# A change to a kernel

A Trainium2 kernel in raw Bass for eight cores. Each change is traced through the code before it is run; then its result is given, and at the end why.

## The inputs

From the reference program:

~~~python
kernel_name = 'mk_decoder_preln_d2_seqx_r8_a4bdd4'
~~~

The reference program's inputs, by name, type and shape, before any split over the cores:

~~~text
x: float32 [128, 64, 128]
ctx_1024: float32 [128, 64, 128]
mask_BxSxS2_ff0: float32 [128, 64, 64]
L0_attn_Wq: float32 [128, 128]
L0_attn_bq: float32 [128]
L0_attn_Wk: float32 [128, 128]
L0_attn_bk: float32 [128]
L0_attn_Wv: float32 [128, 128]
L0_attn_bv: float32 [128]
L0_attn_Wo: float32 [128, 128]
L0_attn_bo: float32 [128]
L0_attn_phase: float32 [16, 3]
L0_attn_threshold: float32 []
L0_attn_temperature: float32 []
L0_ffn_gate_w: float32 [8, 128]
L0_ffn_gate_b: float32 [8]
L0_ffn_w1: float32 [8, 256, 128]
L0_ffn_b1: float32 [8, 256]
L0_ffn_w3: float32 [8, 256, 128]
L0_ffn_b3: float32 [8, 256]
L0_ffn_w2: float32 [8, 128, 128]
L0_ffn_b2: float32 [8, 128]
L0_ffn_sw1: float32 [256, 128]
L0_ffn_sb1: float32 [256]
L0_ffn_sw3: float32 [256, 128]
L0_ffn_sb3: float32 [256]
L0_ffn_sw2: float32 [128, 128]
L0_ffn_sb2: float32 [128]
L1_attn_basis_w: float32 [64, 128]
L1_attn_core: float32 [64, 64]
L1_attn_head_residual: float32 [16, 64, 64]
L1_attn_v_w: float32 [128, 128]
L1_attn_v_b: float32 [128]
L1_attn_o_w: float32 [128, 128]
L1_attn_o_b: float32 [128]
L1_xattn_ln_g: float32 [128]
L1_xattn_ln_b: float32 [128]
L1_xattn_cln_g: float32 [128]
L1_xattn_cln_b: float32 [128]
L1_xattn_Wq: float32 [128, 1024]
L1_xattn_Wkv: float32 [128, 128]
L1_xattn_Wout: float32 [1024, 128]
L1_xattn_W1: float32 [128, 1024]
L1_xattn_W2: float32 [512, 128]
L1_ffn_w12: float32 [8, 512, 128]
L1_ffn_w3: float32 [8, 128, 256]
L1_ffn_gate_w: float32 [8, 128]
~~~

## The kernel

This version passes the check below. Parts that the changes do not touch are left out, as marked.

~~~python
import math
from contextlib import ExitStack, contextmanager
import concourse.bass as bass
from concourse import mybir
F32 = mybir.dt.float32
F32R = mybir.dt.float32r
ALU = mybir.AluOpType
ACT = mybir.ActivationFunctionType
AX = mybir.AxisListType
CORES = 8
WHOLE_BATCH, S, D = 128, 64, 128
B = WHOLE_BATCH // CORES
TOK = B * S
P = 128
TILE = 2 * S
NT = TOK // TILE
ST = 512
JT = ST // TILE
H = 16
HD = D // H
HK = H * S
# ... lines 22 to 25 left out
def apart(eng, sem):
    eng.sem_inc(sem, 1)
# ... lines 28 to 41 left out
        def sb(part, shape, dtype=F32):
            return ctx.enter_context(nc.sbuf_tensor(f"{name}_{part}", shape, dtype))
# ... lines 44 to 54 left out
    def then(instruction, before=False):
# ... lines 56 to 67 left out
def each(ticks, fn, later=0):
    return [(tick + later, 1, lambda _, k=k: fn(k)) for k, tick in enumerate(ticks)]
# ... lines 70 to 74 left out
def layer_norm(sb, sems, name, n, twice=False):
# ... lines 76 to 78 left out
    stats_done, moments_done, inverting, shift_done, power_set, apart_dve, apart_pool = sems(*(
# ... lines 80 to 131 left out
def first_layer(nc, io, kept, early):
    with phase(nc, "one") as (sb, ps, sem, sems, open_block):
        HP, W = H // 2, HD + 1
        E, EX, Y, R, RING, UP_RING = 8, 9, 10, 3, 5, 6
# ... lines 136 to 139 left out
        ident, wq, wk, wv, wo = (project_w[:, n * P:(n + 1) * P] for n in range(5))
        bq, bk, bv = (project_w[:, 5 * P + n:5 * P + n + 1] for n in range(3))
        head_mask = project_w[:, 5 * P + 3:5 * P + 3 + HP]
        x, q_all, vblock, scored, e, bias = kept.x, early.q_all, early.vblock, early.scored, early.e, early.bias
# ... lines 144 to 164 left out
        inv_t, bound, least, warm = (sb(n, [P, 1]) for n in ("inv_t", "bound", "least", "warm"))
        bv_wide, brow, bo = sb("bv_wide", [P, P]), sb("brow", [P, D]), project_w[:, 5 * P + 3 + HP:5 * P + 3 + HP + D]
        r_memory = sb("r_memory", [P, 2 * ST])
# ... lines 168 to 174 stand in the diff
        up_b, down_b = sb("up_b", [P, EX, 4]), sb("down_b", [P, D])
        not_first = sb("not_first", [P, JT * E])
        xnT, xnT_high, xnT_low = kept.xnT, kept.xnT_high, kept.xnT_low
        LR = S
        core, core_t = (kept.latent_w[:, n * LR:(n + 1) * LR] for n in range(2))
        heads = kept.latent_w[:, 2 * LR:].rearrange("r (h s) -> r h s", s=LR)
        basis_t = kept.weights[:, SECOND_W[0]:sum(SECOND_W[:2])]
# ... lines 182 to 184 left out
        cw = sb("cw", [P, NT, EX])
        bank = ps("bank", [P, 8, ST])
        S_BANK, PT_BANK, O_BANK, T_BANK, Q_BANK, K_BANK = 0, 2, 4, 5, 6, 7
        Y_BANK, R_BANK = Q_BANK, K_BANK
        H_BANK, EXPERT_BANK, FRONT_BANK, C_BANK = 0, 5, 7, O_BANK
        s_ps = bank[:, S_BANK:S_BANK + 2, :].rearrange("p b t -> p (b t)")
        pt_ps = bank[:, PT_BANK:PT_BANK + 2, :].rearrange("p b t -> p (b t)")
# ... lines 192 to 198 left out
        up_in = [sem(f"up_in{g}") for g in range(EX // R)]
        step, angles_done, sines, cleared = sems("step", "angles_done", "sines", "cleared")
        warm_set, warmed, bound_ready, factors_ready, mask_done, mask_parted_high, mask_parted_low, xn_dve = sems(
# ... lines 202 to 215 left out
        up_high_ready, up_low_ready, h_done, first_ready, product_ready, gate_clamped, linear_clamped, gated_ready, hidden_ready, expert_done, weighed_ready, added = sems(
# ... lines 217 to 222 left out
        apart_pool, apart_dve, same_set = sems("apart_pool", "apart_dve", "same_set")
# ... lines 224 to 227 left out
        scale = HD ** -0.5
        BODY, LATER, ADD_LATER = 10, 3, 4
        LOGITS = (BODY, BODY + 5)
        MIX = (BODY + 4, BODY + EX + 4)
        BY_DVE, BY_ACT, BY_POOL = (range(0, 4), range(0, 1)), (range(4, 5), range(1, 5)), (range(5, HP), range(5, HP))
        COMBINE, NEXT, ASK = 2, BODY + EX + ADD_LATER, BODY + 2 * EX
# ... lines 234 to 238 left out
        late = lambda tick, fn: ((tick, JT + 1, fn), (tick + JT + 2, NT - JT - 1, lambda k: fn(JT + 1 + k)))
# ... lines 240 to 243 left out
        def output_of(m):
            s, ei = divmod(m, EX)
# ... lines 246 to 255 left out
        def _(sp):
# ... lines 257 to 261 left out
            sp.dma_start(kept.latent_w[:, :], io["latent_w"][:, :]).then_inc(latent_in, 16)
# ... lines 263 to 268 left out
            for g in range(EX // R):
                if g >= UP_RING // R:
                    sp.wait_ge(up_low_ready, (g + 1) * R - UP_RING)
                at = g * R % UP_RING
                sp.dma_start(up[:, at:at + R, :, :], io["up0"][:, g * R:(g + 1) * R, :, :]).then_inc(up_in[g], 16)
# ... lines 274 to 277 left out
            sp.dma_start(kept.weights[:, :], io["second_w"][:, :]).then_inc(next_in, 16)
        @block.gpsimd
        def _(pool):
# ... lines 281 to 287 left out
                last = pool.memset(vblock[c * S:(c + 1) * S, :, :, c * W + HD:c * W + W], 1.0)
            last.then_inc(cleared, 1)
            pool.wait_ge(cleared, 2)
# ... lines 291 to 297 stand in the diff
                apart(pool, apart_pool)
                for h in BY_POOL[s]:
                    last = pool.tensor_scalar(kblock[:, h, half(s)], k_all[:, half(s)], head_mask[:, h:h + 1], 0.0, ALU.mult, ALU.add)
                last.then_inc(spread_pool, 1)
            def bias_rows(s):
                pool.wait_ge(brow_ready, 1)
                apart(pool, apart_pool)
                pool.wait_ge(xn_ready, s + 1)
                apart(pool, apart_pool)
                if s == 0:
                    pool.wait_ge(xn_dve, 1)
                    apart(pool, apart_pool)
                rows = x[:, s * JT:(s + 1) * JT, :]
                pool.tensor_tensor(rows, rows, brow[:, None, :].broadcast_to([P, JT, D]), ALU.add).then_inc(rows_biased, 1)
            def part_rows(i):
                pool.wait_ge(front_high, i + 1)
                apart(pool, apart_pool)
                pool.wait_ge(front_ready, i + 1)
# ... lines 316 to 322 stand in the diff
                    wait(pool, added, n)
                    rows = x[:, (n // Y) * JT:(n // Y + 1) * JT, :]
                    pool.tensor_tensor(rows, weighed[:, n % RING], rows, ALU.add).then_inc(added, 1)
            sums = kept.sums[:, :].rearrange("p (h s) -> p h s", s=LR)
            mean, by_half = kept.mean[:, :], lambda hf: heads[:, hf * HP:(hf + 1) * HP, :]
            COMBINED = (
# ... lines 329 to 332 left out
                (lambda: pool.tensor_tensor(core, core, core_t, ALU.add),
                 lambda: pool.tensor_scalar(core, core, 0.5, 0.0, ALU.mult, ALU.add),
                 lambda: pool.tensor_tensor(core, core, mean, ALU.subtract),
                 lambda: pool.tensor_scalar(core, core, 1.0 / H, 0.0, ALU.mult, ALU.add)),
                (lambda: pool.tensor_tensor(heads, heads, core[:, None, :].broadcast_to([P, H, LR]), ALU.add),))
            def combine(k):
                at = sum(len(steps) for steps in COMBINED[:k])
                if k == 0:
                    pool.wait_ge(latent_in, 16)
                for n, step_of in enumerate(COMBINED[k]):
                    if at + n:
                        pool.wait_ge(latent_step, at + n)
                    step_of().then_inc(latent_step, 1)
            spread_keys(0)
            at_ticks(pool, (6 + JT - 1, 1, lambda _: part_rows(JT - 1)), (5, NT, lambda i: expert_invert(pool, i)),
# ... lines 348 to 354 stand in the diff
            def mask_sums():
                pe.wait_ge(factors_ready, 1)
                for hf in range(2):
                    for c in range(2):
                        rows = slice(hf * S, hf * S + TERMS)
                        last = pe.matmul(s_ps[c * S:(c + 1) * S, hf * ST:(hf + 1) * ST], of_query[rows, :],
                                         factors[rows, :, :].rearrange("p h s -> p (h s)"), start=True, stop=True, tile_position=(hf * S, c * S))
                last.then_inc(mask_done, 1)
            def turn_rows(s):
# ... lines 364 to 367 left out
                for j in range(JT):
                    last = pe.transpose(bank[:, T_BANK, j * P:(j + 1) * P], xn0[:, s * JT + j, :], ident)
# ... lines 370 to 377 left out
            def project_values(s):
                for b in range(B // 2):
                    for c in range(2):
                        last = pe.matmul(bank[c * S:(c + 1) * S, PT_BANK + s, b * S:(b + 1) * S],
                                         xnT0[:, s, b * S:(b + 1) * S], by_pair(wv)[:, :, c, :], start=True, stop=True, tile_position=(0, c * S))
                last.then_inc(v_done, 1)
            def scores(i):
                if i % JT == 0:
                    s = i // JT
                    pe.wait_ge(q_ready, s + 1)
                    for spread in (spread_dve, spread_act, spread_pool):
                        pe.wait_ge(spread, s + 1)
                if i == 0:
                    pe.wait_ge(sines, 2)
                if i == 0:
                    pe.wait_ge(same_set, 1)
                wait(pe, shifted_ready, i)
                for b in range(2):
                    at = slice(i * TILE + b * S, i * TILE + (b + 1) * S)
                    for hf in range(2):
                        rows = slice(hf * S, (hf + 1) * S)
                        last = pe.matmul(s_ps[b * S:(b + 1) * S, hf * ST:(hf + 1) * ST], q_all[rows, at],
                                         kblock[rows, :, at], start=True, stop=False, tile_position=(hf * S, b * S))
                if i == 0:
# ... lines 402 to 409 stand in the diff
                    pe.matmul(bank[:, into, :], kept.same[:, :], kept.same[:, None, :].broadcast_to([P, 4, P]), start=True, stop=True)
            def busy_after_scores(_):
                pe.wait_ge(shifted_ready, NT)
                stay_busy(S_BANK, 4)
            def turn_weights(i):
# ... lines 415 to 418 left out
                for g in range(HP):
                    last = pe.transpose(pt_ps[:, g * P:(g + 1) * P], e[:, i % 2, g * P:(g + 1) * P], ident)
# ... lines 421 to 443 left out
            def turn_outputs(i):
# ... lines 445 to 447 left out
                pe.transpose(bank[:, T_BANK, i % JT * P:(i % JT + 1) * P], ao[:, i, :], ident).then_inc(ao_done, 1)
# ... lines 449 to 454 left out
            def turn_front(i):
# ... lines 456 to 460 left out
                pe.transpose(bank[:, FRONT_BANK, i % JT * P:(i % JT + 1) * P], xn[:, i % 2, :], ident).then_inc(front_done, 1)
# ... lines 462 to 475 left out
            def hidden_products(m):
                s, ei = divmod(m, EX)
                if ei == 0:
                    pe.wait_ge(front_low, (s + 1) * JT)
                if s == 0:
                    pe.wait_ge(up_low_ready, ei + 1)
# ... lines 482 to 484 left out
                for b in range(4):
                    if b % 2 == 0:
                        wait(pe, first_ready, 2 * m + b // 2 - 1)
# ... lines 488 to 524 left out
            def ask(k):
                if k == 0:
                    pe.wait_ge(latent_step, LATENT_STEPS)
                    pe.wait_ge(next_keys, 1)
                    pe.wait_ge(first_ready, 4 * EX)
                    pe.wait_ge(product_ready, 4 * EX)
# ... lines 531 to 533 left out
                for hf in range(2):
                    n, at = 2 * k + hf, slice(hf * S, (hf + 1) * S)
                    for c in range(2):
                        last = pe.matmul(bank[c * S:(c + 1) * S, H_BANK + n % 4, :], heads[at, n + c * HP, :], kept.keys[at, half(0)],
                                         start=True, stop=True, tile_position=(hf * S, c * S))
                last.then_inc(ask_done, 1)
            mask_sums()
            pe.wait_ge(project_in, 16)
# ... lines 542 to 548 stand in the diff
                     (3, JT, turn_outputs), (1, NT, turn_weights), (3 + JT, JT, lambda k: turn_outputs(JT + k)),
                     (3, NT, project_outputs), (2, NT, weigh_values), *late(6, turn_front), (2, 2, turn_context),
                     *each(LOGITS[1:], lambda _: gate_logits(1)), *each(MIX, turn_mix),
                     (NEXT + 3, 1, turn_next), (NEXT + 4, 1, keys_next),
                     (BODY + LATER, 2 * EX - 1, outputs), (ASK + 1, 1, lambda _: outputs(2 * EX - 1)),
                     (ASK, 2, lambda k: [ask(2 * k + n) for n in range(2)]), (NT, BODY - NT, busy_after_scores))
            pe.wait_ge(c_ready, 2)
            stay_busy(C_BANK, 8)
        @block.vector
        def _(dve):
# ... lines 559 to 564 left out
            def reduce_angles():
# ... lines 566 to 569 left out
                then(dve.tensor_tensor(angles[:, :, :], phases, quarters[:, :, None].broadcast_to([P, 2, HH]), ALU.add))
                then(dve.tensor_scalar(turns[:, :, :], angles[:, :, :], 1 / (2 * math.pi), MAGIC, ALU.mult, ALU.add))
                then(dve.tensor_scalar(turns[:, :, :], turns[:, :, :], MAGIC, None, ALU.subtract))
# ... lines 573 to 577 left out
            def mask_factors():
                dve.wait_ge(sines, 1)
                then(dve.tensor_tensor(pair[:, :], angles[:, 0, :], angles[:, 1, :], ALU.mult))
                dve.tensor_tensor(factors, of_key[:, None, :].broadcast_to([P, HH, S]), pair[:, :, None].broadcast_to([P, HH, S]),
                                  ALU.mult).then_inc(factors_ready, 1)
            def temperature():
                then(dve.tensor_scalar(inv_t[:, :], tmp, 1e-6, None, ALU.add))
                then(dve.reciprocal(inv_t[:, :], inv_t[:, :]))
# ... lines 586 to 592 stand in the diff
                dve.tensor_scalar(k_all[:, half(s)], bank[:, K_BANK, :], bk, None, ALU.add).then_inc(k_ready, 1)
            def spread_keys(s):
                dve.wait_ge(k_ready, s + 1)
                for h in BY_DVE[s]:
                    last = dve.tensor_scalar(kblock[:, h, half(s)], k_all[:, half(s)], head_mask[:, h:h + 1], None, ALU.mult)
                last.then_inc(spread_dve, 1)
            def shift(i):
                dve.wait_ge(s_done, i + 1)
                dve.tensor_reduce(top[:, i % 2, :], by_head(s_ps), axis=AX.X, op=ALU.max).then_inc(topped, 1)
                dve.wait_ge(topped, i + 1)
                wait(dve, e_ready, i - 1)
                dve.tensor_tensor(by_head(scored[:, i % 2, :]), by_head(s_ps), top[:, i % 2, :, None].broadcast_to([P, H, S]), ALU.subtract)\
                    .then_inc(shifted_ready, 1)
            def normalise(i):
# ... lines 607 to 609 left out
                dve.tensor_tensor(ao[:, i, :].rearrange("p (h d) -> p h d", d=HD), o_ps[:, :, 0:HD],
                                  inv[:, i % 2, :, None].broadcast_to([P, H, HD]), ALU.mult).then_inc(out_ready, 1)
            def bias_row(_):
                dve.wait_ge(brow_done, 1)
                dve.tensor_tensor(brow[:, :], bank[:, O_BANK, 0:D], bo, ALU.add).then_inc(brow_ready, 1)
# ... lines 615 to 623 stand in the diff
                dve.tensor_tensor(row(i), bank[:, Y_BANK, i % JT * P:(i % JT + 1) * P], row(i), ALU.add).then_inc(x1_ready, 1)
                dve.wait_ge(x1_ready, i + 1)
                cross_measure(dve, row, i)
# ... lines 627 to 669 left out
            def products(m):
                ei = m % EX
                for hf in range(2):
                    dve.wait_ge(first_ready, 2 * m + hf + 1)
# ... lines 674 to 699 left out
            def queries_next(n):
                dve.wait_ge(ask_done, n // 2 + 1)
                dve.tensor_scalar(kept.qT[:, n * ST:(n + 1) * ST], bank[:, H_BANK + n % 4, :], LR ** -0.5, None, ALU.mult).then_inc(ask_dve, 1)
# ... lines 703 to 712 left out
            dve.tensor_scalar(bqs[:, :], bq, scale, None, ALU.mult).then_inc(bias_scaled, 1)
            dve.wait_ge(x_in[1], 16)
            norm_measure(dve, row, 1)
            dve.tensor_copy(bv_wide[:, :], bv.broadcast_to([P, P])).then_inc(wide_ready, 1)
            keys(0)
# ... lines 718 to 728 stand in the diff
        def _(act):
            row = lambda t: x[:, t, :]
            def normalise(s):
# ... lines 732 to 735 left out
            def normalise_front(i):
                wait(act, front_done, i - 1)
                expert_apply(act, lambda t: xn[:, t % 2, :], row, i, rows_ready)
            def evacuate_rows(s):
                act.wait_ge(t_done, s + 1)
                act.activation(xnT0[:, s, :], bank[:, T_BANK, :], ACT.Copy).then_inc(xnT_ready, 1)
# ... lines 742 to 744 left out
            def queries(s):
                act.wait_ge(bias_scaled, 1)
                act.wait_ge(q_done, s + 1)
                act.activation(q_all[:, half(s)], bank[:, Q_BANK, :], ACT.Identity, bias=bqs[:, 0:1], scale=scale).then_inc(q_ready, 1)
            def values(s):
                act.wait_ge(cleared, 2)
                act.wait_ge(v_done, s + 1)
                for c in range(2):
                    into, products = values_of(s, c)
                    last = act.activation(into, products, ACT.Copy)
                last.then_inc(values_ready, 1)
            def spread_keys(s):
                act.wait_ge(k_ready, s + 1)
                for h in BY_ACT[s]:
                    last = act.activation(kblock[:, h, half(s)], k_all[:, half(s)], ACT.Copy, scale=head_mask[:, h:h + 1])
                last.then_inc(spread_act, 1)
            def keys(s):
                act.wait_ge(k_done, s + 1)
                act.activation(k_all[:, half(s)], bank[:, K_BANK, :], ACT.Identity, bias=bk).then_inc(k_ready, 1)
            def mask_sigmoids():
                act.wait_ge(mask_done, 1)
                act.wait_ge(bound_ready, 1)
                act.activation(bias[:, :], s_ps, ACT.Sigmoid, bias=bound[:, 0:1], scale=inv_t[:, 0:1]).then_inc(sines, 1)
            def mask_logarithms():
                act.wait_ge(sines, 2)
# ... lines 770 to 776 stand in the diff
                act.activation(e[:, i % 2, :], scored[:, i % 2, :], ACT.Exp).then_inc(e_ready, 1)
            def evacuate_weights(i):
                act.wait_ge(pt_done, i + 1)
                wait(act, o_done, i - 1)
                act.activation(pt[:, i % 2, :], pt_ps, ACT.Copy).then_inc(pt_ready, 1)
            def square_context(s):
                act.wait_ge(ctx_in, 2 * 16)
                act.activation(r[:, s, :], r[:, s, :], ACT.Square).then_inc(squared, 1)
            def evacuate_context(s):
                act.wait_ge(r_done, s + 1)
                act.activation(rT[:, s * JT:(s + 1) * JT, :].rearrange("p t d -> p (t d)"), bank[:, R_BANK, :], ACT.Copy)\
                    .then_inc(rT_ready, 1)
            def evacuate_outputs(i):
                act.wait_ge(ao_done, i + 1)
                act.activation(aoT[:, tile(i)], bank[:, T_BANK, i % JT * P:(i % JT + 1) * P], ACT.Copy).then_inc(aoT_ready, 1)
            def front(i):
                act.wait_ge(front_done, i + 1)
                turned = bank[:, FRONT_BANK, i % JT * P:(i % JT + 1) * P]
                act.activation(xnT_high[:, tile(i)], turned, ACT.Copy).then_inc(front_high, 1)
                act.activation(xnT[:, tile(i)], turned, ACT.Copy).then_inc(front_ready, 1)
            def part_up(ei):
                act.wait_ge(up_in[ei // R], 16)
                act.activation(up_high[:, ei].rearrange("p b f -> p (b f)"), up[:, ei % UP_RING].rearrange("p b f -> p (b f)"), ACT.Copy)\
                    .then_inc(up_high_ready, 1)
            def route_exponentials(s):
                act.wait_ge(route, s * ROUTE + EXP_INPUT)
                act.activation(ex[:, :, :], shifted[:, :, :], ACT.Exp).then_inc(exped, 1)
            def evacuate_mix(s):
                act.wait_ge(c_done, s + 1)
                wait(act, expert_done, (s - 1) * Y + BIASED + 1)
                act.activation(cwT[0:EX, :], bank[0:EX, C_BANK, :], ACT.Copy, scale=ALPHA).then_inc(c_ready, 1)
            def body(m):
                ei = m % EX
                act.wait_ge(moe_in, 5 * 16)
                for hf in range(2):
                    act.wait_ge(h_done, 4 * m + 2 * hf + 1)
                    wait(act, product_ready, 2 * (m - R) + hf + 1)
                    act.activation(first[:, m % R, hf, :], bank[:, H_BANK + 2 * hf, :], ACT.Identity,
                                   bias=up_b[:, ei, 2 * hf:2 * hf + 1]).then_inc(first_ready, 1)
                if m:
                    gate(m - 1)
            def gate(m):
                act.wait_ge(gate_clamped, m + 1)
                wait(act, hidden_ready, m - R + 1)
                act.activation(gated[:, m % R, :], prod[:, m % R, 0, :], ACT.Silu, scale=ALPHA).then_inc(gated_ready, 1)
            def weigh(m):
                for n in outputs_with(m):
# ... lines 824 to 831 left out
                    else:
                        for j in range(JT):
                            last = act.activation(weighed[:, n % RING, j, :], product[:, j, :], ACT.Copy,
                                                  scale=cw[:, s * JT + j, y:y + 1])
# ... lines 836 to 838 left out
            def evacuate_next(_):
# ... lines 840 to 842 left out
                act.activation(xnT[:, half(0)], bank[:, NEXT_BANK, :], ACT.Copy).then_inc(next_rows, 1)
            def evacuate_keys(_):
                act.wait_ge(next_keys_done, 1)
                act.activation(kept.keys[:, half(0)], bank[:, NEXT_BANK, :], ACT.Copy).then_inc(next_keys, 1)
            def queries_next(n):
                act.wait_ge(ask_done, n // 2 + 1)
                act.activation(kept.qT[:, n * ST:(n + 1) * ST], bank[:, H_BANK + n % 4, :], ACT.Copy, scale=LR ** -0.5).then_inc(ask_act, 1)
# ... lines 850 to 859 left out
            queries(0)
            spread_keys(0)
            part_mask()
# ... lines 863 to 873 stand in the diff
    with phase(nc, "two") as (sb, ps, sem, sems, open_block):
        HP, W, KV, C, E = H // 2, HD + 1, 64, 4, 8
        RING, UP_RING, UP_GROUP = 3, 4, 2
        x, xn, xnT, xnT_high, xnT_low = kept.x, kept.xn, kept.xnT, kept.xnT_high, kept.xnT_low
        ident, basis_t, wv, wo, wkv, bo, bv, gain, offset, cgain, coffset = (
            kept.weights[:, sum(SECOND_W[:n]):sum(SECOND_W[:n + 1])] for n in range(len(SECOND_W)))
        bv_wide, brow, warm = sb("bv_wide", [P, P]), sb("brow", [P, D]), sb("warm", [P, 1])
        w_high, w_low, keys_all = kept.w_high, kept.w_low, kept.keys
        heads = kept.latent_w[:, 2 * S:].rearrange("r (h s) -> r h s", s=S)
        query_memory = kept.qT
        qT = carve(query_memory, 0, 2, HP, ST)
        first, hidden = carve(query_memory, 0, RING, 2, ST), carve(query_memory, RING * 2 * ST, RING, 2, ST)
        scored, e = (sb(n, [P, 2, HK]) for n in ("scored", "e"))
        top, total, inv = (sb(n, [P, 2, H]) for n in ("top", "total", "inv"))
        with ExitStack() as latent_only:
            early = lambda part, shape: latent_only.enter_context(nc.sbuf_tensor(f"two_{part}", shape, F32))
            vblock = early("vblock", [P, B, HP, 2 * W])
            causal, pt, wq = early("causal", [P, HK]), early("pt", [P, 2, HK]), early("wq", [P, HP, P])
        up_high, up_low = (sb(n, [P, E, 4, P], F32R) for n in ("up_high", "up_low"))
        ptx = sb("ptx", [P, 2, HP, TILE])
        ao_memory = sb("ao_memory", [P, 2 * TOK])
        ao, aoT, up = carve(ao_memory, 0, NT, D), carve(ao_memory, TOK, TOK), carve(ao_memory, 0, UP_RING, 4, P)
# ... lines 896 to 913 left out
        S_BANK, PT_BANK, O_BANK, T_BANK, CONTEXT_BANK, YX_BANK, FRONT_BANK = 0, 2, 4, 5, 6, 6, 7
        FEED_BANKS, DOWN_BANK, H_BANK, EXPERT_BANK, LOGIT_BANK = (2, 4, 2, 4, 0, 0, 0, 0), (4, 0), 0, 4, (5, 6)
        s_ps, pt_ps = two_banks(S_BANK), two_banks(PT_BANK)
# ... lines 917 to 944 left out
        rows_ready, last_done, last_high, last_ready, last_low, logits_done, route, exped, cw_ready, up_high_ready, \
            up_low_ready, h_done, first_ready, hidden_ready, expert_done, added = sems(
                "rows_ready", "last_done", "last_high", "last_ready", "last_low", "logits_done", "route", "exped", "cw_ready",
                "up_high_ready", "up_low_ready", "h_done", "first_ready", "hidden_ready", "expert_done", "added")
        apart_pool, apart_dve = sems("apart_pool", "apart_dve")
# ... lines 950 to 952 left out
        WIDE, BODY, LATER = 11, 22, 2
        ASK = (((2, range(0, 4)), (3, range(4, HP))), ((8, range(HP, HP + 2)), (9, range(HP + 2, HP + 4)), (10, range(HP + 4, 2 * HP))),
# ... lines 955 to 957 left out
        LOGITS = (BODY + 1, BODY + 5)
# ... lines 959 to 970 left out
        ASK_BANKS = (5, 6, 7, 5, 6, 7, 5, 6) + (0, 1, 0, 1, 2, 3, 0, 1) + (5, 6, 7, 5, 6, 7, 5, 6)
# ... lines 972 to 974 left out
        def query_of(n):
            s, k = (n // HP + 1) % 2, n % HP
            scale, product = KV ** -0.5, bank[:, ASK_BANKS[n], :]
# ... lines 978 to 1003 left out
        def _(sp):
# ... lines 1005 to 1012 left out
            for g in range(E // UP_GROUP):
                if g >= UP_RING // UP_GROUP:
                    sp.wait_ge(up_low_ready, (g + 1) * UP_GROUP - UP_RING)
                at = g * UP_GROUP % UP_RING
                sp.dma_start(up[:, at:at + UP_GROUP], io["up1"][:, g * UP_GROUP:(g + 1) * UP_GROUP, :, :]).then_inc(up_in[g], 16)
# ... lines 1018 to 1026 left out
        def _(pool):
# ... lines 1028 to 1040 left out
            def shift(i):
                pool.wait_ge(topped, i + 1)
                apart(pool, apart_pool)
                pool.tensor_tensor(by_head(scored[:, i % 2, :]), by_head(scored[:, i % 2, :]), wide(top[:, i % 2, :]),
                                   ALU.subtract).then_inc(shifted_ready, 1)
# ... lines 1046 to 1053 left out
            def part_front(i, high, ready, low):
# ... lines 1055 to 1058 left out
                pool.tensor_tensor(xnT_low[:, tile(i)], xnT[:, tile(i)], xnT_high[:, tile(i)].bitcast(F32), ALU.subtract).then_inc(low, 1)
            part_last = lambda i: part_front(i, last_high, last_ready, last_low)
            def shift_wide(i):
                pool.wait_ge(topx, i + 1)
                apart(pool, apart_pool)
                pool.tensor_tensor(by_head(scored[:, i % 2, :]), by_head(scored[:, i % 2, :]), wide(top[:, i % 2, :]),
                                   ALU.subtract).then_inc(shiftx_ready, 1)
# ... lines 1066 to 1076 left out
        def _(pe):
            def stay_busy(into, count):
                for _ in range(count):
                    pe.matmul(bank[:, into, :], kept.same[:, :], kept.same[:, None, :].broadcast_to([P, 4, P]), start=True, stop=True)
# ... lines 1081 to 1162 left out
            def turn_outputs(i):
# ... lines 1164 to 1167 left out
                pe.transpose(bank[:, T_BANK, of_half(i)], ao[:, i, :], ident).then_inc(ao_done, 1)
            def project_outputs(i):
                pe.wait_ge(aoT_ready, i + 1)
                pe.matmul(bank[:, T_BANK, of_half(i)], aoT[:, tile(i)], wo, start=True, stop=True).then_inc(y_done, 1)
# ... lines 1172 to 1192 left out
            def turn_again(i):
# ... lines 1194 to 1198 left out
                pe.transpose(bank[:, FRONT_BANK, of_half(i)], xn[:, i, :], ident).then_inc(front_done, 1)
# ... lines 1200 to 1262 left out
            def turn_last(i):
# ... lines 1264 to 1268 left out
                pe.transpose(bank[:, FRONT_BANK, of_half(i)], xn[:, i, :], ident).then_inc(last_done, 1)
# ... lines 1270 to 1276 left out
            def hidden_products(m):
                s, ei = divmod(m, E)
                if ei == 0:
                    pe.wait_ge(last_low, (s + 1) * JT)
                if s == 0:
                    pe.wait_ge(up_low_ready, ei + 1)
# ... lines 1283 to 1285 left out
                for b in range(4):
                    if b % 2 == 0:
                        wait(pe, first_ready, 2 * m + b // 2 - 1)
# ... lines 1289 to 1316 left out
        def _(dve):
            row = lambda t: x[:, t, :]
            def part_weights(_):
                dve.wait_ge(w_parted_high, 1)
                dve.tensor_tensor(w_low[:, :, :].rearrange("p g c -> p (g c)"), wq[:, :, :].rearrange("p g c -> p (g c)"),
                                  w_high[:, :, :].rearrange("p g c -> p (g c)").bitcast(F32), ALU.subtract).then_inc(w_parted_low, 1)
            def values(s):
                dve.wait_ge(v_done, s + 1)
                into, products = values_of(s, 0)
                dve.tensor_copy(into, products).then_inc(v_dve, 1)
            def queries(n):
                dve.wait_ge(q_done, n + 1)
                if n >= HP and n % HP < 2:
                    dve.wait_ge(s_done, n // HP * JT)
                into, products, scale, _ = query_of(n)
                dve.tensor_scalar(into, products, scale, None, ALU.mult).then_inc(q_dve, 1)
            def add_bias(i):
# ... lines 1334 to 1337 left out
                dve.tensor_tensor(scored[:, i % 2, :], s_ps, causal[:, :], ALU.add).then_inc(added_bias, 1)
                dve.wait_ge(added_bias, i + 1)
                dve.tensor_reduce(top[:, i % 2, :], by_head(scored[:, i % 2, :]), axis=AX.X, op=ALU.max).then_inc(topped, 1)
            def normalise(i):
# ... lines 1342 to 1344 left out
                dve.tensor_tensor(ao[:, i, :].rearrange("p (h d) -> p h d", d=HD), o_ps[:, :, 0:HD],
                                  inv[:, i % 2, :, None].broadcast_to([P, H, HD]), ALU.mult).then_inc(out_ready, 1)
# ... lines 1347 to 1349 left out
            def residual(i):
                dve.wait_ge(y_done, i + 1)
                dve.wait_ge(rows_biased, i // JT + 1)
                dve.tensor_tensor(row(i), bank[:, T_BANK, of_half(i)], row(i), ALU.add).then_inc(x4_ready, 1)
# ... lines 1354 to 1360 left out
            def part_w1(_):
                dve.wait_ge(w1_high_ready, 1)
                dve.tensor_tensor(w1_low[:, :], w1, w1_high[:, :].bitcast(F32), ALU.subtract).then_inc(w1_low_ready, 1)
# ... lines 1364 to 1407 left out
            def part_up(ei):
                if ei == 0:
                    early_used(dve)
                dve.wait_ge(up_high_ready, ei + 1)
                dve.tensor_tensor(up_low[:, ei], up[:, ei % UP_RING], up_high[:, ei].bitcast(F32), ALU.subtract).then_inc(up_low_ready, 1)
# ... lines 1413 to 1441 left out
            def products(m):
                for hf in range(2):
                    dve.wait_ge(first_ready, 2 * m + hf + 1)
# ... lines 1445 to 1448 left out
            def add(m):
                s, ei = divmod(m, E)
# ... lines 1451 to 1462 left out
            dve.tensor_copy(bv_wide[:, :], bv.broadcast_to([P, P])).then_inc(wide_ready, 1)
# ... lines 1464 to 1471 left out
        def _(act):
# ... lines 1473 to 1481 left out
            def evacuate_rows(_):
                act.wait_ge(t_done, 1)
                act.activation(xnT[:, half(1)], bank[:, T_BANK, :], ACT.Copy).then_inc(row_ready, 1)
# ... lines 1485 to 1488 left out
            def keys(_):
                act.wait_ge(k_done, 1)
                act.activation(keys_all[:, half(1)], bank[:, O_BANK, :], ACT.Copy).then_inc(k_ready, 1)
            def values(s):
                act.wait_ge(v_done, s + 1)
                into, products = values_of(s, 1)
                act.activation(into, products, ACT.Copy).then_inc(v_act, 1)
            def queries(n):
                act.wait_ge(q_done, n + 1)
                if n >= HP and n % HP < 2:
                    act.wait_ge(s_done, n // HP * JT)
                into, products, scale, _ = query_of(n)
                act.activation(into, products, ACT.Copy, scale=scale).then_inc(q_act, 1)
            def exponentials(i):
# ... lines 1503 to 1505 left out
            def evacuate_weights(i):
                act.wait_ge(pt_done, i + 1)
                wait(act, o_done, i - 1)
                act.activation(pt[:, i % 2, :], pt_ps, ACT.Copy).then_inc(pt_ready, 1)
            def evacuate_outputs(i):
                act.wait_ge(ao_done, i + 1)
                act.activation(aoT[:, tile(i)], bank[:, T_BANK, of_half(i)], ACT.Copy).then_inc(aoT_ready, 1)
            def evacuate_context(s):
                act.wait_ge(c_done, s + 1)
                act.activation(cnT[:, half(s)], bank[:, CONTEXT_BANK, :], ACT.Identity, bias=coffset, scale=cgain).then_inc(c_ready, 1)
            def context_keys(s):
                act.wait_ge(kx_done, s + 1)
                act.activation(context_k[:, half(s)], bank[:, CONTEXT_BANK, :], ACT.Copy).then_inc(kx_ready, 1)
# ... lines 1519 to 1522 left out
            def front(i):
# ... lines 1524 to 1528 left out
                act.activation(xnT_high[:, tile(i)], turned, ACT.Identity, bias=offset, scale=gain).then_inc(front_high, 1)
                act.activation(xnT[:, tile(i)], turned, ACT.Identity, bias=offset, scale=gain).then_inc(front_ready, 1)
            def last_front(i):
# ... lines 1532 to 1536 left out
                act.activation(xnT_high[:, tile(i)], turned, ACT.Copy).then_inc(last_high, 1)
                act.activation(xnT[:, tile(i)], turned, ACT.Copy).then_inc(last_ready, 1)
            def part_w1(_):
                act.wait_ge(feed_in, 2 * 16)
                act.activation(w1_high[:, :], w1, ACT.Copy).then_inc(w1_high_ready, 1)
            def tangents(n):
                act.wait_ge(feed_done, 2 * n + 1)
                wait(act, feed_ready, n - 1)
                act.activation(gated[:, n % 2, :], bank[:, FEED_BANKS[n], :], ACT.Tanh, scale=0.5).then_inc(tangents_ready, 1)
# ... lines 1546 to 1551 left out
            def evacuate_wide(i):
# ... lines 1553 to 1556 left out
                act.activation(ptx[:, i % 2], pt_ps.rearrange("p (g t) -> p g t", t=TILE), ACT.Copy).then_inc(ptx_ready, 1)
            def outputs_wide(i):
# ... lines 1559 to 1562 left out
                act.activation(oT.rearrange("p g b s -> p b g s"), bank[:, O_BANK:O_BANK + 2, :].rearrange("p b (g s) -> p b g s", s=S),
                               ACT.Copy).then_inc(oT_ready, 1)
            def part_up(ei):
                act.wait_ge(up_in[ei // UP_GROUP], 16)
                act.activation(up_high[:, ei].rearrange("p b f -> p (b f)"), up[:, ei % UP_RING].rearrange("p b f -> p (b f)"), ACT.Copy)\
                    .then_inc(up_high_ready, 1)
            def route_exponentials(s):
                act.wait_ge(route, s * ROUTE + EXP_INPUT)
                act.activation(ex[:, :, :], shifted[:, :, :], ACT.Tanh, scale=0.5).then_inc(exped, 1)
            def body(m):
                for hf in range(2):
# ... lines 1574 to 1577 left out
                    act.activation(first[:, m % RING, hf, :], bank[:, H_BANK + 2 * hf, :], ACT.Silu).then_inc(first_ready, 1)
# ... lines 1579 to 1592 left out
def build(nc, io):
    io["stored_out"] = [nc.alloc_semaphore(name=f"out_stored{u}") for u in range(2)]
    with ExitStack() as whole:
        def keep(part, shape, dtype=F32):
            return whole.enter_context(nc.sbuf_tensor(f"kept_{part}", shape, dtype))
        kept, early = Buffers(), Buffers()
        kept.x, kept.xnT = keep("x", [P, NT, D]), keep("xnT", [P, TOK])
        kept.xnT_high, kept.xnT_low = (keep(n, [P, TOK], F32R) for n in ("xnT_high", "xnT_low"))
        kept.latent_w, kept.mean, kept.sums = (keep(n, [P, w]) for n, w in (("latent_w", 2 * S + H * S), ("mean", S), ("sums", H * S // 2)))
        kept.same = keep("same", [P, P], F32R)
# ... lines 1603 to 1608 left out
        kept.qT, kept.xn, kept.keys = keep("qT", [P, 2 * H // 2 * ST]), keep("xn", [P, NT, D]), keep("keys", [P, TOK])
        kept.w_high, kept.w_low = (keep(n, [P, H // 2, P], F32R) for n in ("w_high", "w_low"))
        kept.weights = keep("weights", [P, sum(SECOND_W)])
        kept.mask, _ = keep("mask", [P, NT, S]), keep("rest_of_attention", [P, S])
# ... lines 1613 to 1629 left out
    which = np.full((S, 2), -1)
# ... lines 1631 to 1698 left out
        for core in range(CORES):
# ... lines 1700 to 1705 left out
~~~

## The check

Each version is built for the chip and then run in the instruction-level simulator with its race detector on. The run must end, and the outputs must be finite and agree with the reference within bounds. A version can fail by a data race, a semaphore race, a deadlock, NaN or inf, wrong values, a read of memory that it has not written, or a refusal by the build. The simulator fills memory that was never written with NaN and refuses most reads of bytes that still belong to an earlier tile.

## Change 1, to the kernel above

~~~diff
--- before.py
+++ after.py
@@ -168,7 +168,7 @@
         r = carve(r_memory, 0, 2, ST)
         crossed, xn, cwT = carve(r_memory, 0, 2, D), carve(r_memory, 2 * D, 2, D), carve(r_memory, ST, ST)
         decay, rT = sb("decay", [P, ST]), sb("rT", [P, NT, D])
-        mask_high, mask_low = (sb(n, [P, HK], F32R) for n in ("mask_high", "mask_low"))
+        mask_parts = sb("mask_parts", [P, HK], F32R)
         up = sb("up", [P, UP_RING, 4, P])
         up_high, up_low = (sb(n, [P, EX, 4, P], F32R) for n in ("up_high", "up_low"))
         gate, gate_b = sb("gate", [P, E]), sb("gate_b", [P, E])
@@ -291,7 +291,8 @@
             pool.memset(cw[:, :, 0:1], 1 / ALPHA).then_inc(cw_set, 1)
             norm_invert_first(pool)
             pool.wait_ge(project_in, 16)
-            pool.tensor_copy(kept.same[:, :], ident).then_inc(same_set, 1)
+            pool.tensor_tensor(kept.same[:, :].rearrange("p (c s) -> p c s", s=S), ident[:, None, 0:S].broadcast_to([P, 2, S]),
+                               ident[:, None, S:P].broadcast_to([P, 2, S]), ALU.add).then_inc(same_set, 1)
             norm_invert(pool, 1)
             def spread_keys(s):
                 pool.wait_ge(k_ready, s + 1)
@@ -316,7 +317,14 @@
                 apart(pool, apart_pool)
                 pool.tensor_tensor(xnT_low[:, tile(i)], xnT[:, tile(i)], xnT_high[:, tile(i)].bitcast(F32), ALU.subtract)\
                     .then_inc(front_low, 1)
+            def part_up(ei):
+                pool.wait_ge(up_high_ready, ei + 1)
+                apart(pool, apart_pool)
+                pool.tensor_tensor(up_low[:, ei], up[:, ei % UP_RING], up_high[:, ei].bitcast(F32), ALU.subtract).then_inc(up_low_ready, 1)
             def add(m):
+                if m + ADD_LATER < 2 * EX:
+                    pool.wait_ge(first_ready, 2 * (m + ADD_LATER) + 1)
+                    apart(pool, apart_pool)
                 for n in outputs_with(m):
                     pool.wait_ge(weighed_ready, n + 1)
                     apart(pool, apart_pool)
@@ -348,7 +356,7 @@
                      (2, 1, lambda _: spread_keys(1)),
                      (3, NT, lambda i: cross_invert(pool, i)), *late(6, lambda i: i == JT - 1 or part_rows(i)),
                      *each((2, 5), bias_rows), (BODY + ADD_LATER, 2 * EX - LAST, add), (NEXT, 2, lambda k: next_invert(pool, k)),
-                     (COMBINE, len(COMBINED), combine))
+                     (4, UP_RING, part_up), (BODY + 2, EX - UP_RING, lambda k: part_up(UP_RING + k)), (COMBINE, len(COMBINED), combine))
             pool.wait_ge(next_in, 16)
         @block.tensor
         def _(pe):
@@ -402,8 +410,7 @@
                     pe.wait_ge(mask_parted_low, 1)
                 for hf in range(2):
                     columns = slice(hf * ST, (hf + 1) * ST)
-                    pe.matmul(s_ps[:, columns], kept.same[:, :], mask_high[:, columns], start=False, stop=False)
-                    last = pe.matmul(s_ps[:, columns], kept.same[:, :], mask_low[:, columns], start=False, stop=True)
+                    last = pe.matmul(s_ps[:, columns], kept.same[:, :], mask_parts[:, columns], start=False, stop=True)
                 last.then_inc(s_done, 1)
             def stay_busy(into, count):
                 for _ in range(count):
@@ -542,7 +549,9 @@
             turn_rows(0)
             project_keys(0)
             project_queries(0)
+            stay_busy(T_BANK, 3)
             turn_rows(1)
+            stay_busy(PT_BANK, 4)
             at_ticks(pe, (0, NT, scores), (0, 1, lambda _: project_keys(1)), (0, 1, lambda _: [project_values(s) for s in range(2)]),
                      (1, 1, lambda _: project_queries(1)), (1, 1, bias_row), *each(LOGITS[:1], gate_logits),
                      (BODY, 2 * EX, hidden_products), (NT, BODY - NT, busy_after_scores),
@@ -586,7 +595,7 @@
                 dve.tensor_scalar(bound[:, :], thr, inv_t[:, 0:1], -1.0, ALU.mult, ALU.mult).then_inc(bound_ready, 1)
             def part_mask():
                 dve.wait_ge(mask_parted_high, 1)
-                dve.scalar_tensor_tensor(out=mask_low[:, :], in0=bias[:, :], scalar=0.3, in1=mask_high[:, :].bitcast(F32),
+                dve.scalar_tensor_tensor(out=mask_parts[S:P, :], in0=bias[S:P, :], scalar=0.3, in1=mask_parts[S:P, :].bitcast(F32),
                                          op0=ALU.mult, op1=ALU.subtract).then_inc(mask_parted_low, 1)
             def keys(s):
                 dve.wait_ge(k_done, s + 1)
@@ -615,9 +624,6 @@
             def run_context(s):
                 dve.wait_ge(squared, s + 1)
                 dve.tensor_tensor_scan(r[:, s, :], decay[:, :], r[:, s, :], 0.0, ALU.mult, ALU.add).then_inc(r_ready, 1)
-            def part_up(ei):
-                dve.wait_ge(up_high_ready, ei + 1)
-                dve.tensor_tensor(up_low[:, ei], up[:, ei % UP_RING], up_high[:, ei].bitcast(F32), ALU.subtract).then_inc(up_low_ready, 1)
             def residual(i):
                 dve.wait_ge(y_done, i + 1)
                 dve.wait_ge(rows_biased, i // JT + 1)
@@ -718,11 +724,10 @@
             spread_keys(0)
             part_mask()
             at_ticks(dve, (3, NT, normalise), *each(LOGITS[:1], route_scores), (BODY, 2 * EX, products), (5, NT, cross), (0, NT, shift),
-                     (BODY - 3, 3, lambda k: [part_up(UP_RING * k // 3 + n) for n in range(UP_RING // 3)]), (3, NT, residual),
+                     (3, NT, residual),
                      (2, 1, lambda _: spread_keys(1)), (1, 1, bias_row), (0, 2, run_context),
                      *each(LOGITS[1:], lambda _: route_scores(1)), *each(LOGITS[:1], route_pick), *each(LOGITS[:1], route_mix, 1),
                      *each(LOGITS[1:], lambda _: route_pick(1), 2), *each(LOGITS[1:], lambda _: route_mix(1), 3),
-                     (BODY + 3, EX - UP_RING, lambda k: part_up(UP_RING + k)),
                      (NEXT, 2, measure_next), (ASK, 1, lambda _: multiply(2 * EX - 1)), (ASK, 2, lambda k: [queries_next(HP // 2 * k + n) for n in (1, 3)]),
                      (ASK + 1, LAST, lambda k: add_last(2 * Y - LAST + k)))
         @block.scalar
@@ -770,7 +775,7 @@
                 act.activation(bias[:, :], bias[:, :], ACT.Ln, bias=least[:, 0:1]).then_inc(sines, 1)
             def part_mask():
                 act.wait_ge(sines, 3)
-                act.activation(mask_high[:, :], bias[:, :], ACT.Copy, scale=0.3).then_inc(mask_parted_high, 1)
+                act.activation(mask_parts[:, :], bias[:, :], ACT.Copy, scale=0.3).then_inc(mask_parted_high, 1)
             def exponentials(i):
                 act.wait_ge(shifted_ready, i + 1)
                 wait(act, pt_done, i - 1)
@@ -863,11 +868,11 @@
             evacuate_rows(1)
             act.activation(warm[:, :], least[:, :], ACT.Exp)
             at_ticks(act, *each(LOGITS[:1], route_exponentials), (BODY, 2 * EX, body), (ASK, 1, lambda _: gate(2 * EX - 1)),
-                     (0, 1, lambda _: keys(1)), (0, 2, values), (1, NT, exponentials), (1, 1, lambda _: queries(1)),
-                     (3, NT, evacuate_outputs),
-                     (2, 1, lambda _: spread_keys(1)), (0, 2, square_context), (2, 2, evacuate_context), *late(6, front),
+                     (0, 1, lambda _: keys(1)), (0, 1, lambda _: [values(s) for s in range(2)]),
+                     (0, 2, square_context), (3, NT, evacuate_outputs), (1, NT, evacuate_weights), (1, 1, lambda _: queries(1)),
+                     (0, NT, exponentials), (2, 1, lambda _: spread_keys(1)), (2, 2, evacuate_context), *late(6, front),
                      (3, UP_RING, part_up), (BODY + 1, EX - UP_RING, lambda k: part_up(UP_RING + k)), (4, NT, normalise_cross),
-                     *late(5, normalise_front), (1, NT, evacuate_weights), *each(LOGITS[1:], lambda _: route_exponentials(1), 1), *each(MIX, evacuate_mix),
+                     *late(5, normalise_front), *each(LOGITS[1:], lambda _: route_exponentials(1), 1), *each(MIX, evacuate_mix),
                      (BODY + LATER, 2 * EX - 1, weigh), (ASK + 1, 1, lambda _: weigh(2 * EX - 1)), (NEXT + 1, 2, normalise_next),
                      (NEXT + 3, 1, evacuate_next), (NEXT + 4, 1, evacuate_keys), (ASK, 2, lambda k: [queries_next(HP // 2 * k + n) for n in (0, 2)]))
 def second_layer(nc, io, kept):
~~~

### Trace

1. Hunks in diff order.
- `mask_high`/`mask_low` become one `mask_parts` [P, HK] F32R.
- Pool writes `kept.same` as a sum of the two column halves of `ident`. It still increments `same_set`.
- Pool gains `part_up`, and `add` gains a wait on `first_ready`.
- Pool's schedule gains `part_up` at ticks 4..9 and 12..14.
- `scores` issues one mask matmul per half instead of two.
- PE gains `stay_busy(T_BANK, 3)` before `turn_rows(1)` and `stay_busy(PT_BANK, 4)` after it.
- DVE `part_mask` writes only rows S:P of `mask_parts`. DVE `part_up` and its two schedule entries go.
- ACT `part_mask` writes all of `mask_parts`.
- ACT's schedule puts both `values` at tick 0, `exponentials` at tick i instead of i+1, and `evacuate_weights` ahead of them.

2. Mask arithmetic. Is the folded product still the whole mask? `same[p, c*64+s] = ident[p, s] + ident[p, 64+s]`, which is 1 where p mod 64 = s. A matmul computes lhsT.T @ rhs, so output row m receives `mask_parts[m%64] + mask_parts[m%64+64]`. Rows 0..63 hold the high part. Rows 64..127 hold `0.3*bias - high`. The sum is right if rows m and m+64 of the mask agree. `mask_sums` uses the same `of_query[rows, :]` and `factors[rows]` for c = 0 and c = 1 and writes `s_ps[c*S:(c+1)*S]`, so the two row halves agree. How `thr` and `tmp` are filled is left out; a threshold common to all rows fits their use. The numbers close on the printed lines.

3. Writers of `mask_parts`. ACT writes all 128 rows and increments `mask_parted_high`. DVE waits for 1, rewrites rows 64..127 in place and increments `mask_parted_low`. PE has `pe.wait_ge(mask_parted_low, 1)`. Both DVE SBUF inputs start at partition 64, the same quadrant. The update is element for element. The chain ACT, DVE, PE covers both halves.

4. Matmul flags. `scores` writes `q·k` with `start=True, stop=False`, then the mask with `start=False, stop=True`. Dropping one middle matmul leaves the group begun and ended, so the accumulation closes.

5. New Pool sum. `ident[:, None, 0:S].broadcast_to([P, 2, S])` and the output view are all [P, 2, 64]. All operands are in SBUF, which GpSimd may use. `project_in` is waited on first, so `ident` has landed. The write itself is sound.

6. Who waits for that write? The printed PE wait is in `scores`: `if i == 0: pe.wait_ge(same_set, 1)`. The PE stream now runs `mask_sums()`, `pe.wait_ge(project_in, 16)`, `turn_rows(0)`, `project_keys(0)`, `project_queries(0)`, `stay_busy(T_BANK, 3)`, `turn_rows(1)`, `stay_busy(PT_BANK, 4)`, and only then `at_ticks` with `scores(0)`. `stay_busy` reads `kept.same[:, :]` both as stationary and as moving operand and has no wait of its own. So is there an indirect edge from Pool's sum to PE before the first `stay_busy`?

7. Looking for that edge. Pool's order is `norm_invert_first(pool)`, wait `project_in`, the sum, `norm_invert(pool, 1)`. Rows of half 0 need the first inversion, which precedes the sum. Only half 1 needs `norm_invert(pool, 1)`, which follows it. `turn_rows(0)` and the two projections use half 0 only. `project_in` orders the DMA against both engines but not Pool against PE. Pool's `cleared` and `cw_set` also precede the sum. `spread_pool` follows it, but PE waits for that only in `scores`. The bodies of `turn_rows` waits, `project_keys` and `project_queries` are partly left out; nothing printed places a `same_set` wait there, and the one kept in `scores` would be redundant if it were there. The read in `stay_busy(T_BANK, 3)` is unordered with the Pool write. The Trainium skill's architecture page says that engines run in parallel and synchronise only through semaphores.

8. What would be seen? Pool's short sum probably finishes before PE has transposed, waited for evacuation and projected, so the bytes are probably valid by then and the scratch product is discarded. The defect is a missing order rather than a bad value. `stay_busy(PT_BANK, 4)` comes after `turn_rows(1)`, which probably inherits an edge through `norm_invert(pool, 1)`, so it is the lesser concern.

9. Banks of the fillers. `project_keys(0)` consumes `xnT0` half 0, which ACT copied from T_BANK, so the bank is free again before the filler. PE then overwrites it in `turn_rows(1)`. PT_BANK's filler is followed by `project_values` with `start=True` on the same engine. MATMULs complete in program order by the TensorE page. No printed line shows a bank conflict.

10. Moved `part_up`. Pool waits `up_high_ready, ei + 1`; ACT produces 1..6 at ticks 3..8 and 7..9 at ticks 11..13. Pool runs ei = 0 at tick 4, ei = 5 at tick 9, ei = 6 at tick 12, ei = 8 at tick 14. PE needs `up_low_ready` 1 at tick 10, 7 at tick 16 and 9 at tick 18. SP's third group waits for 9-6 = 3, given at tick 6. Every `up_low_ready` increment is now Pool's and in order, so the counts close.

11. `add` wait. add(0) at tick 14 waits `first_ready` 9, given by the first half of `body(4)` at tick 14. add(13) at tick 27 waits 2*17+1 = 35, within the final 36; add(14) skips the wait. `body(m+4)` needs `product_ready` 2m+3, from DVE `products(m+1)`. ACT's `weigh(m)` before it needs at most an `added` count several behind, through the ring of 5. No cycle appears.

12. ACT order. Tick 0: `values` waits `v_done` 2 from PE `project_values` after `scores(0)`, then `exponentials(0)` needs DVE `shift(0)` in tick 0. Tick 1: PE `turn_weights(0)` has e(0), so `evacuate_weights(0)` is served, then `exponentials(1)`. Tick 3: `evacuate_outputs(0)` needs PE `turn_outputs(0)` and DVE `normalise(0)`, both fed by tick 2. Tick 7: `evacuate_weights(6)` uses e(6) of tick 6. No deadlock closes here.

13. Weighing. Mask folding, the `part_up` move and the ACT reorder hold on the printed lines. The first fault met is the PE read of `kept.same` in `stay_busy(T_BANK, 3)` before any printed wait on `same_set`. It is missing on every schedule unless an unseen line supplies the edge. The forecast is a data race.

Verdict before the run: it fails with a data race (chance of passing: 24 in 100).

### Result

The version failed with a data race.

~~~text
RaceCondition: Single-core race (core 0)
READ(kept_same) without proper synchronization with prior op WRITE(kept_same) which is Pool instruction #16, but this READ is only synchronized with Pool instructions through #15.
Prior Instruction I-102 :  PL TensorTensor wait:S[one_project_in]>=16 out=[dt.float32r@kept_same_set:[[128, 128], [1, 128]]] in=[dt.float32@one_project_w_set:[[781, 128], [0, 2], [1, 64]], dt.float32@one_project_w_set+64:[[781, 128], [0, 2], [1, 64]]] op=AluOpType.add  update:S[one_same_set]++1
Current Instruction I-466 :  PE Matmult out=[dt.float32@one_bank_set+2560:[[4096, 128], [1, 512]]] in=[dt.float32r@kept_same_set:[[128, 128], [0, 4], [1, 128]], dt.float32r@kept_same_set:[[128, 128], [1, 128]]] start_tensor_calc=True stop_tensor_calc=True tile_size=(128, 128) tile_position=(0, 0) 
~~~

## Trying a fix

Steps 6 and 7 found this. I-102, Pool #16, is the `kept.same` sum; I-466 is a `stay_busy(T_BANK, 3)` matmul, since offset 2560 is 5 banks of 512. PE is ordered only through Pool #15. The `same_set` wait must precede the first filler, which covers both fillers.

~~~diff
--- before.py
+++ after.py
@@ -550,4 +550,5 @@
             project_keys(0)
             project_queries(0)
+            pe.wait_ge(same_set, 1)
             stay_busy(T_BANK, 3)
             turn_rows(1)
~~~

The wait orders every later PE read of `kept.same` after the Pool sum, whose own increment is counted. The sum needs `project_in` and the first inversion, neither likely to depend on PE's later work, so no cycle should form. `same_set` rises only once, so the second wait in `scores` stays harmless. The remaining risk is a fault hidden behind this early one, in the left-out waits around the moved `part_up` or the reordered ACT work. Chance of passing: 77 in 100.

The patched version passed the check.

The pass confirms that the missing order was the fault in the simulator; the patched version was not run on a chip. The patch cures it and keeps the change's fillers. PE can no longer start the first filler ahead of Pool's sum; whether `turn_rows(1)` was already held behind the sum rests on left-out waits. The second wait, in `scores`, is now redundant and adds no order. The forecast's "neither likely to depend on PE's later work" guessed at left-out waits. No run tested the other hunks alone.

## Why change 1 failed

The rule is in the Trainium skill's architecture page: engines run in parallel and are ordered only by semaphores. Before the change, the printed `stay_busy` calls came after `scores(0)`, whose wait on `same_set` covered them through PE's program order.

A chip may read the buffer early. The first filler's product is scratch, overwritten in T_BANK by `turn_rows(1)`, and a late Pool write would still be awaited before `scores` uses the buffer, so wrong outputs are unlikely (not run).

The trace in hindsight. Steps 6 and 7 decided it.

Step 12 is wrong for one of the two it names: "Tick 3: `evacuate_outputs(0)` needs PE `turn_outputs(0)` and DVE `normalise(0)`, both fed by tick 2." Both are scheduled at tick 3, `(3, JT, turn_outputs)` and `(3, NT, normalise)`. The work of tick 2, `(2, NT, weigh_values)`, feeds `normalise(0)`, but `turn_outputs(0)` reads `ao`, which `normalise(0)` writes only at tick 3. Its conclusion of no deadlock survives, since the patched version passed.

Step 11's 9, 35 and 36 recount correctly. Step 2 assumed the left-out threshold rows, and step 7 relied on left-out waits; the patched version's pass and the message, respectively, settle these for the simulator. Step 8's timing was a guess that no result tests.

To carry over. When filler matmuls are moved or added earlier on PE, find who writes the operands they read and check that a wait, either on that write's own increment or through a chain of semaphores that follows the write, orders it before the first filler, even if the product is discarded.
